# A change to a kernel

A Trainium2 kernel in raw Bass. Each change is traced through the code before it is run; then its result is given, and at the end why.

## The inputs

The reference program's inputs, by name, type and shape:

~~~text
x: float32 [16, 64, 512]
ctx_1024: float32 [16, 1601, 512]
mask_1x1xSxS2_ik0: int32 [1, 1, 64, 1601]
L0_xattn_w_q: float32 [512, 512]
L0_xattn_w_k: float32 [512, 512]
L0_xattn_w_v: float32 [512, 512]
L0_xattn_w_o: float32 [512, 512]
L0_attn_w_qkv: float32 [512, 1536]
L0_attn_b_qkv: float32 [1536]
L0_attn_a_q: float32 [32, 16]
L0_attn_b_q: float32 [16, 32]
L0_attn_a_v: float32 [32, 16]
L0_attn_b_v: float32 [16, 32]
L0_attn_w_proj: float32 [512, 512]
L0_attn_b_proj: float32 [512]
L0_ffn_wg1: float32 [512, 128]
L0_ffn_bg1: float32 [128]
L0_ffn_wg2: float32 [128, 40]
L0_ffn_bg2: float32 [40]
L0_ffn_We: float32 [20, 512, 512]
L0_ffn_be: float32 [20, 512]
~~~

## The kernel

This version passes the check below. Parts that the changes do not touch are left out, as marked.

~~~python
import concourse.bass as bass
from concourse import mybir
from contextlib import ExitStack
class Tally:
    def __init__(self, sem):
        self.sem, self.n = sem, 0
    def on(self, ins):
        self.n += 1
        ins.then_inc(self.sem, 1)
        return ins
def perceiver(nc, t, out):
    f32, f32r, i32, u32 = mybir.dt.float32, mybir.dt.float32r, mybir.dt.int32, mybir.dt.uint32
    ALU, ACT, AX = mybir.AluOpType, mybir.ActivationFunctionType, mybir.AxisListType
# ... lines 14 to 20 stand in the diff
        def sem(name):
            return root.enter_context(nc.semaphore(name))
        def sb(name, shape, dt=f32, es=root):
            return es.enter_context(nc.sbuf_tensor(name, shape, dt))
        banks = root.enter_context(nc.psum_tensor("bank", [128, 8, 512], f32))
        pb = [banks[:, i, :] for i in range(8)]
        scores = banks[:, 4:8, 0:CW]
        turned, spreads = [banks[:, 3, 256 * j:256 * j + 256].rearrange("p (g q) -> p g q", g=4) for j in range(2)]
        scores2, turned2 = banks[:, 4:8, 0:256].rearrange("p j (t k) -> p j t k", t=4), banks[:, 4:8, 256:384].rearrange(
            "p (h b) (c q) -> p b h c q", b=2, c=2)
        cst = sb("cst", [128, 384])
        x_sb = sb("x_sb", [128, 8, D])
# ... lines 33 to 37 left out
        acc = sb("acc", [128, NB * 256 + 2 * NB * 8])
        acct = acc[:, 0:NB * 256].rearrange("p (b n) -> p b n", b=NB)
        nm, ls = [acc[:, NB * 256 + j * 128:NB * 256 + (j + 1) * 128].rearrange("p (b h) -> p b h", b=NB)
                  for j in range(2)]
        raw = sb("raw", [128, 2, 4, D])
        wh = [[sb(f"wh0{j}", [128, 4, D], f32r) for j in range(2)]]
        mbd = sb("mbd", [128, 2, 128])
        lasting = ExitStack()
        wk = [sb(f"wk{j}", [128, 4, D], f32r, lasting) for j in range(2)]
        wv = [sb(f"wv{j}", [128, 4, D], f32r, lasting) for j in range(2)]
        craw = sb("craw", [128, 4, CW], f32, lasting)
# ... lines 49 to 56 left out
        wo_in = sb("wo_in", [128, 4, D], f32, early_in)
# ... lines 58 to 61 left out
        kk = sb("kk", [128, 4, CW], f32, lasting)
        vv = sb("vv", [128, 4, D], f32, lasting)
        lora = vv[0:16, 0, :].rearrange("p (j n) -> p j n", j=4)
        nmn = sb("nmn", [128, 2, 8], f32, lasting)
        lsn = sb("lsn", [128, 2, 8], f32, lasting)
        cor = sb("cor", [128, 2, 8], f32, lasting)
        first = ExitStack()
        cm = sb("cm", [128, NC_], f32, first)
        fl = sb("fl", [128, 16], f32, first)
        rows = sb("rows", [128, 4], f32, first)
        fr = sb("fr", [NC_, 1], f32, first)
        frow = sb("frow", [1, 32], f32, first)
        xt = [sb(f"xt{j}", [128, 4, 512], f32r, first) for j in range(2)]
        xn = sb("xn", [128, 2, D], f32, first)
        first.close()
        second = ExitStack()
# ... lines 78 to 84 stand in the diff
        lasting.close()
        xu = [sb(f"xu{j}", [128, 4, T], f32r) for j in range(2)]
        wh.append([sb(f"wh1{j}", [128, 4, D], f32r) for j in range(2)])
        bro = sb("bro", [128, D + 4 * 4 + 40])
        g1 = [sb(f"g1{j}", [128, 4, 128], f32r) for j in range(2)]
        gw = sb("gw", [128, 24])
        nbias = sb("nbias", [128, 8])
        bl = sb("bl", [128, 8])
        bproj, bcol, bg2 = bro[:, 0:D], bro[:, D:D + 16], bro[:, D + 16:D + 36]
        mid = ExitStack()
        kT = sb("kT", [128, 4, T], f32, mid)
        wh.append([sb(f"wh2{j}", [128, 4, D], f32r, mid) for j in range(2)])
        v2 = sb("v2", [128, 8, D], f32, mid)
        q2 = sb("q2", [128, 4, T], f32, mid)
        p2b = sb("p2b", [128, 8, 2, 64], f32, mid)
        pt2 = raw[:, 1].rearrange("p k n -> p (k n)").rearrange("p (s t q) -> p s t q", s=2, t=8)
        mx2 = sb("mx2", [128, 2, 16], f32, mid)
        ls2 = sb("ls2", [128, 3, 16], f32, mid)
        wh.append([sb(f"wh3{j}", [128, 4, D], f32r, mid) for j in range(2)])
        mid.close()
        xm = sb("xm", [128, 2, D])
        hx = xm[:, :, :].rearrange("p j n -> p (j n)")
        be = sb("be", [128, D])
# ... lines 108 to 118 left out
        tab = sb("tab", [128, BLOCKS])
        tok = sb("tok", [128, BLOCKS], u32)
        m12 = sb("m12", [128, 2, 8, E])
        sel = mbd[:, :, :].rearrange("p j n -> p (j n)")[:, 0:8 * E].rearrange("p (i e) -> p i e", e=E)
# ... lines 123 to 135 left out
        wr = sb("wr", [128, 4, 4, D])
        xi = sb("xi", [128, X, D])
        xall = acc[:, 0:8 * D].rearrange("p (i n) -> p i n", i=8)
        blk_in = acc[:, 3200:3200 + 16 * BLOCKS].rearrange("p (j b) -> p j b", j=16)
        p2 = [xall[:, 6:8, :].rearrange("p i n -> p (i n)").rearrange("p (t b k) -> p t b k", t=8, b=2), p2b[:, :, :, :]]
        g1raw = xall[:, 5, :].rearrange("p (k n) -> p k n", k=4)
        yo = [xm[:, 0, :], xm[:, 1, :], hT[:, 0:D], hT[:, D:T]]
# ... lines 143 to 147 left out
        wraws = [raw[:, r] for r in range(2)] + [wr[:, r] for r in range(4)]
# ... lines 149 to 153 left out
        place1, iota, b128 = cs2[:, 360:376], cs2[:, 376:504], cs2[:, 504:504 + BLOCKS]
        no_place = cs2[:, 539:539 + BLOCKS]
        names = """d_cst d_x0 d_x1 d_ctx d_cap d_xn d_raw0 d_raw1 d_par
            v_own p_ids v_ids g_rstd v_mv v_var v_xn p_xt a_xt v_xt a_w v_w p_q a_q g_own g_zero
            a_ctx v_ctx p_k a_k v_k p_v a_v p_s v_max a_exp v_pt d_sh p_pv v_o v_cap v_cor a_cor v_rl g_pn v_dg p_dg  v_lora s_bar
            a_h v_h g_h p_o v_x1 s_redo v_r g_r g_ln a_nx p_n a_n v_n2 p_wl a_wl v_wl p_bl v_bl p_qd a_qd v_qd
            p_kT a_kT p_v2 a_v2 a_w2 v_w2 g_we g_xb p_sc v_sm a_e2 v_rl2 g_p2 p_t2 a_t2 p_a2 a_h2 v_h2 p_pj v_x2 p_n2 a_n2
            d_g1 d_gate a_g1 v_g1 p_g1 a_gelu p_lg v_lg a_le v_pre p_cnt v_orep v_tab p_tab v_tok v_ji
            g_gt v_sg p_gT a_gT p_be v_y g_xi a_we v_we a_wx v_wx p_xo a_xo v_xo p_y a_y v_out d_out
            """.split()
        S = {n: sem(n) for n in names}
        d_we = [sem(f"d_we{i}") for i in range(R)]
        d_xi = [sem(f"d_xi{i}") for i in range(X)]
        d_yo = [sem(f"d_yo{i}") for i in range(4)]
        d_ga = [sem(f"d_ga{i}") for i in range(8)]
# ... lines 169 to 175 stand in the diff
            return pe.matmul(o, lhs[1], rhs[0], start=False, stop=stop)
        def turn4(pe, bank, of, n=128):
            for k in range(4):
                last = pe.transpose(bank[0:n, k * 128:(k + 1) * 128], of(k), ident)
            return last
        def kview(bank):
            return bank[:, :].rearrange("p (k n) -> p k n", k=4)
        def made(n):
            return 25 * (n // 8) + (0, 4, 7, 10, 13, 16, 19, 22)[n % 8]
        def shared(n):
            return CW * (n % 8 + 1) % 128
        def tile_columns(v, k, j):
# ... lines 188 to 192 left out
        def frame(p8):
            return pp[:, D * p8 + PW:D * p8 + D]
        def weight_columns(n, p8, i4):
            c = D * p8 + PW - CW * (n % 8) % 128 + 128 * i4
            return pp[:, c:c + 128]
        uses = [("q", m) for m in range(4)] + [("k", g) for g in range(4)] + [("q", 4 + m) for m in range(4)]
        for n in range(16 * NC_):
            uses += [("k", 4 * n + g) for g in range(4) if n] + [("v", j) for j in range(made(n), made(n + 1))]
            if n == NB - 1:
                uses += [("e", i) for i in range(EARLY)]
        use_of = {use: n for n, use in enumerate(uses)}
        def read_by(what, i):
            if what == "k":
                return S["v_k" if i % 2 else "a_k"], i // 2 + 1
            return S[{"q": "a_q", "v": "a_v", "e": "v_x1"}[what]], i + 1
# ... lines 208 to 214 left out
        def tensor(pe):
# ... lines 216 to 233 left out
            def k_part(n, g):
                c = columns(n)
                pe.wait_ge(S["v_w"], 2)
                pe.wait_ge(S["v_ctx"], n + 1)
                for ready in freed("k", 4 * n + g):
                    pe.wait_ge(*ready)
                for k in range(4):
                    last = mm3(pe, at("k", 4 * n + g)[:, 0:CW], [w[:, k, g * 128:(g + 1) * 128] for w in wk],
                               [chi[:, k, c], clo[:, k, c]], k == 0, k == 3)
                last.then_inc(S["p_k"], 1)
            def v_part(n, j):
                pe.wait_ge(S["v_w"], 3)
                if j % 25 % 3 == 0 and j % 25 not in (0, 24):
                    pe.wait_ge(S["v_ctx"], n + 2)
# ... lines 248 to 253 left out
            def s_part(n, half):
# ... lines 255 to 258 left out
                if 2 * n + half:
                    pe.wait_ge(S["v_max"], 8 * n + 4 * half)
# ... lines 261 to 263 left out
                for c in range(2):
                    for j in range(4):
                        r = slice(32 * j, 32 * j + 32)
                        last = pe.matmul(scores[64 * c:64 * c + 64, j, :], qc[r, 2 * half + c, 64 * b:64 * b + 64],
                                         kk[r, 2 * half + c, :], start=True, stop=True)
                        if c:
                            last.then_inc(S["p_s"], 1)
            def pv_part(n, half):
                if half == 0:
                    pe.wait_ge(S["d_sh"], 256 * (n + 1))
                    pe.wait_ge(S["a_v"], made(n + 1))
                    if n:
                        pe.wait_ge(S["v_o"], n)
# ... lines 277 to 285 left out
            def spread(n):
                pe.wait_ge(S["v_o"], n)
                for p8 in range(8):
                    half, j = divmod(p8, 4)
                    pe.wait_ge(S["v_dg"], 8 * (n - 16) + p8 + 1)
                    for c in range(2):
                        last = pe.matmul(spreads[32 * j:32 * j + 32, 2 * half + c, :], one32[:, :],
                                         zero[:, 64 * c:64 * c + 64], start=True, stop=True)
                    last.then_inc(S["p_dg"], 1)
            def out_product(i):
                for k in range(4):
                    last = mm3(pe, at("e", i)[:, :], [early(v, i)[:, k, :] for v in oh],
                               [v[:, k, :] for v in wh[0]], k == 0, k == 3)
                return last
            def early_out(i):
                pe.wait_ge(S["v_h"], i + 1)
# ... lines 302 to 313 stand in the diff
                    values = list(range(made(n), made(n + 1)))
                    if n:
                        for g in range(3):
                            k_part(n, g)
                    s_part(n, 0)
                    if n:
                        k_part(n, 3)
                    v_part(n, values[0])
                    s_part(n, 1)
                    v_part(n, values[1])
                    if old:
                        pv_part(n - 1, 0)
                        pv_part(n - 1, 1)
                    if old and seg:
                        spread(n - 1)
                    for j in values[2:]:
                        v_part(n, j)
                last = 16 * seg + NB - 1
                if not seg:
                    for i in range(EARLY):
                        early_out(i)
                for half in range(2):
# ... lines 336 to 341 stand in the diff
            pe.matmul(pb[7][0:1, 0:10], fr[:, :], cst[0:NC_, 128:138], start=True, stop=True).then_inc(S["p_ids"], 1)
            turn_x(2)
            turn_x(3)
            pe.wait_ge(S["d_par"], 16)
            pe.wait_ge(S["v_ids"], 3)
            for j in range(2):
                last = pe.matmul(pb[7][:, j * 128:(j + 1) * 128], lora[:, 2 * j, :], lora[:, 2 * j + 1, :], start=True,
                                 stop=True)
            last.then_inc(S["p_ids"], 1)
            queries(0)
            turn_x(4)
            turn_x(5)
            k_part(0, 0)
            k_part(0, 1)
            turn_x(6)
            turn_x(7)
            k_part(0, 2)
            k_part(0, 3)
            queries(1)
            pe.wait_ge(S["v_ids"], 5)
            count = pe.value_load(ids[0:1, 5:6], min_val=1, max_val=5)
            cross(0)
            guards = []
            for seg in range(1, NC_):
                guards.append(pe.If(count > seg))
                guards[-1].__enter__()
                cross(seg)
            while guards:
                if len(guards) == 1:
# ... lines 371 to 382 stand in the diff
                               [v[:, k, hf * 512:(hf + 1) * 512] for v in xu], k == 0, k == 3)
                return last
            def project(i, w, bank):
                for k in range(4):
                    last = mm3(pe, bank[:, :], [v[:, k, i * 128:(i + 1) * 128] for v in xu],
                               [v[:, k, :] for v in w], k == 0, k == 3)
                return last
            def out_tile(i):
# ... lines 391 to 397 stand in the diff
                pe.wait_ge(S["a_nx"], i + 1)
                if i >= 2:
                    pe.wait_ge(S["v_n2"], i - 1)
                elif i == 1:
                    pe.wait_ge(S["v_wl"], 1)
                turn4(pe, pb[3 + i % 2], lambda k: xall[:, i, k * 128:(k + 1) * 128]).then_inc(S["p_n"], 1)
            def queries2(hf, m):
                pe.wait_ge(S["v_n2"], 4 * hf + 4)
                pe.wait_ge(S["v_wl"], 4)
                pe.wait_ge(*before("qd", 4 * hf + m))
                feature_major(m, hf, wh[1], pb[bank_of("qd", 4 * hf + m)]).then_inc(S["p_qd"], 1)
            def keys2(hf, m):
                pe.wait_ge(S["v_w2"], 1)
                pe.wait_ge(*before("kT", 4 * hf + m))
                feature_major(m, hf, wh[2], pb[bank_of("kT", 4 * hf + m)]).then_inc(S["p_kT"], 1)
            def values2(i):
# ... lines 414 to 425 stand in the diff
            pe.wait_ge(S["d_par"], 32)
            pe.wait_ge(S["v_wl"], 4)
            for c in range(8):
                last = pe.matmul(pb[6][:, c:c + 1], mbd[:, c // 4, :], bcol[:, c + c // 4 * 4:c + c // 4 * 4 + 1],
                                 start=True, stop=True)
            last.then_inc(S["p_bl"], 1)
            out_tile(6)
            turn_norm(2)
            turn_norm(3)
            out_tile(7)
            for m in range(4):
                queries2(0, m)
# ... lines 438 to 447 stand in the diff
                if i:
                    pe.wait_ge(S["v_sm"], 2 * i)
                if i % 4 == 0:
                    pe.wait_ge(S["a_qd"], 6 if i else 2)
                    pe.wait_ge(S["v_qd"], 2)
                    pe.wait_ge(S["a_kT"], i + 4)
                if i >= 3:
                    pe.wait_ge(S["v_h2"], i - 2)
                for half in range(2):
                    for b2 in range(2):
                        for c in range(2):
# ... lines 459 to 490 left out
            def dense(what, i):
# ... lines 492 to 497 left out
                elif what == "pj":
# ... lines 499 to 501 left out
                    project(i, wh[0], pb[bank_of("pj", i)]).then_inc(S["p_pj"], 1)
                elif what == "n2":
# ... lines 504 to 507 left out
                    turn4(pe, pb[bank_of("n2", i)], lambda k: xall[:, i, k * 128:(k + 1) * 128]).then_inc(S["p_n2"], 1)
# ... lines 509 to 518 left out
            def gate_part(i, c):
                for k in range(4):
                    last = mm3(pe, pb[bank_of("g1", i)][:, c], [w[:, k, :] for w in g1],
# ... lines 522 to 551 left out
            def turn_tokens(n):
                if n >= LAST:
                    return
                pe.wait_ge(d_xi[n % X], 16 * (n // X + 1))
                if n >= 2:
                    pe.wait_ge(S["v_xo"], n - 1)
                turn4(pe, pb[5 + n % 2], lambda k: xi[:, n % X, k * 128:(k + 1) * 128]).then_inc(S["p_xo"], 1)
# ... lines 559 to 610 left out
        ring = [("o", i) for i in range(EARLY, 8)] + [("qd", m) for m in range(4)]
        ring += [use for m in range(4) for use in (("wl", 4 + m), ("kT", m))] + [("qd", 4)]
        place = [(("wl", k), 4 + k) for k in range(4)] + [(use, n % 3) for n, use in enumerate(ring)]
# ... lines 614 to 617 left out
        done = {"wl": ("v_wl", 0), "o": ("v_x1", 0), "kT": ("a_kT", 0), "v2": ("a_v2", 0),
                "pj": ("v_x2", 0), "n2": ("v_n2", 8), "g1": ("a_gelu", 0)}
        def bank_of(what, i):
            return bank[what, i]
# ... lines 622 to 626 left out
        def before(what, i):
# ... lines 628 to 631 left out
            return S["s_bar"], BARRIER
# ... lines 633 to 640 left out
        def scalar(act):
# ... lines 642 to 646 left out
            def out_weight_hi():
                act.wait_ge(S["p_q"], 8)
                act.wait_ge(d_raw[0], 48)
# ... lines 650 to 655 left out
            def context(n):
# ... lines 657 to 659 left out
                if n % 2 and shared(n):
                    copy(chi[:, :, LEAD - shared(n):LEAD], craw[:, :, CW - shared(n):CW])
                copy(chi[:, :, columns(n)], craw[:, :, :]).then_inc(S["a_ctx"], 1)
            def k_part(n, g):
                act.wait_ge(S["p_k"], 4 * n + g + 1)
                if n:
                    act.wait_ge(S["p_s"], 8 * (n - 1) + 4 * (g // 2) + 4)
                copy(kk[:, g, :], at("k", 4 * n + g)[:, 0:CW]).then_inc(S["a_k"], 1)
# ... lines 668 to 674 left out
            def redo():
                act.drain().then_inc(S["s_redo"], 1)
                for i in range(EARLY):
                    act.wait_ge(S["s_redo"], REDONE + 4 * i)
                    early_hi(i).then_inc(S["s_redo"], 1)
# ... lines 680 to 686 left out
            def exps(n, seg, g):
                b, s = n - 16 * seg, n % 2
                for p8 in (2 * g, 2 * g + 1):
                    bias = nmn[:, s, p8:p8 + 1] if seg else nm[:, b, p8:p8 + 1]
                    total = lsn[:, s, p8:p8 + 1] if seg else ls[:, b, p8:p8 + 1]
                    act.wait_ge(S["v_max"], 8 * n + p8 + 1)
# ... lines 693 to 698 left out
            def cross(seg):
                for n in range(16 * seg, 16 * seg + NB):
# ... lines 701 to 703 left out
                    if n:
                        k_part(n, 0)
                    if n + 1 < 16 * seg + NB:
                        context(n + 1)
                    if n:
                        k_part(n, 2)
# ... lines 710 to 719 left out
                    if not seg and 0 <= n - SPLIT < 2:
                        act.wait_ge(S["v_w"], 4)
                        act.wait_ge(S["v_o"], 2 * (n - SPLIT) + 2)
                        early_hi(n - SPLIT).then_inc(S["a_h"], 1)
                if not seg:
                    for i in range(2, EARLY):
                        act.wait_ge(S["v_o"], 2 * i + 2)
                        act.wait_ge(S["p_o"], i - 1)
                        early_hi(i).then_inc(S["a_h"], 1)
            weight_hi(wh[0], raw[:, 0], (d_raw[0], 16))
# ... lines 730 to 732 left out
            weight_hi(wk, raw[:, 1], (d_raw[1], 16))
            weight_hi(wv, raw[:, 0], (d_raw[0], 32))
# ... lines 735 to 737 left out
            k_part(0, 0)
            turn_x(6)
            turn_x(7)
            k_part(0, 2)
# ... lines 742 to 755 left out
            act.wait_ge(S["s_bar"], BARRIER)
            def weight_lora(j, k):
                act.wait_ge(S["p_wl"], 4 * j + k + 1)
                copy(wh[1 + 2 * j][0][:, k, :], pb[bank_of("wl", 4 * j + k)][:, :]).then_inc(S["a_wl"], 1)
            def queries2(hf, m):
                act.wait_ge(S["p_qd"], 4 * hf + m + 1)
                act.wait_ge(S["v_bl"], 1)
                act.activation(q2[:, m, hf * 512:(hf + 1) * 512], pb[bank_of("qd", 4 * hf + m)][:, :], ACT.Identity,
                               bias=bl[:, m:m + 1]).then_inc(S["a_qd"], 1)
            def keys2(hf, m):
                act.wait_ge(S["p_kT"], 4 * hf + m + 1)
                act.activation(kT[:, m, hf * 512:(hf + 1) * 512], pb[bank_of("kT", 4 * hf + m)][:, :], ACT.Identity,
                               bias=bcol[:, 4 + m:5 + m]).then_inc(S["a_kT"], 1)
            def first_hi(i):
                dst = xu[0][:, :, i * 128:(i + 1) * 128].rearrange("p c (b q) -> p c b q", b=2)
                copy(dst, acct[:, 2 * i:2 * i + 2, :].rearrange("p b (c q) -> p c b q", c=4)).then_inc(S["a_h"], 1)
# ... lines 772 to 782 left out
            for i in range(EARLY, 8):
                first_hi(i)
            weight_lora(0, 0)
            weight_lora(0, 1)
            norm(0, 0, xall[:, 0, :])
            norm(1, 1, xall[:, 1, :])
            weight_lora(0, 2)
            weight_lora(0, 3)
# ... lines 791 to 799 left out
            act.wait_ge(d_raw[0], 64)
            copy(wh[2][0][:, :, :], raw[:, 0]).then_inc(S["a_w2"], 1)
# ... lines 802 to 806 left out
            for m in range(4):
                if m == 2:
                    act.wait_ge(d_raw[0], 80)
                    copy(wh[0][0][:, :, :], raw[:, 0]).then_inc(S["a_w2"], 1)
                weight_lora(1, m)
                keys2(0, m)
            queries2(1, 0)
            def values2(i):
                act.wait_ge(S["p_v2"], i + 1)
                copy(v2[:, i, :], pb[bank_of("v2", i)][:, :]).then_inc(S["a_v2"], 1)
            def we_hi(n):
                act.wait_ge(d_we[n % R], 16 * (n // R + 1))
# ... lines 819 to 826 left out
                copy(wsplit[n % 3][0], wraws[n % R]).then_inc(S["a_we"] if n < E else S["a_wx"], 1)
            def gelu(hf):
# ... lines 829 to 831 left out
                act.activation(hx[:, hf * 512:(hf + 1) * 512], pb[bank_of("g1", hf)][:, :], ACT.Gelu,
                               bias=gw[:, 20:21]).then_inc(S["a_gelu"], 1)
            def beside_read(uses):
                for what, i in uses:
# ... lines 836 to 841 left out
                    elif what == "n2":
                        act.wait_ge(S["p_n2"], i + 1)
                        copy(xu[0][:, :, i * 128:(i + 1) * 128], kview(pb[bank_of("n2", i)])).then_inc(S["a_n2"], 1)
# ... lines 845 to 848 left out
            for step in range(STEPS):
# ... lines 850 to 855 left out
                if 0 <= step - 1 < 8:
                    i = step - 1
                    for h in range(2):
# ... lines 859 to 861 left out
                        else:
                            act.wait_ge(S["p_wl"], 8)
# ... lines 864 to 930 left out
        def vector(dve):
# ... lines 932 to 971 left out
            def context(n):
                dve.wait_ge(S["a_ctx"], n + 1)
                c = columns(n)
                if n % 2 and shared(n):
                    ahead = slice(LEAD - shared(n), LEAD)
                    rest(clo[:, :, ahead], craw[:, :, CW - shared(n):CW], chi[:, :, ahead])
                rest(clo[:, :, c], craw[:, :, :], chi[:, :, c]).then_inc(S["v_ctx"], 1)
# ... lines 979 to 984 left out
            def k_part(n, g):
                dve.wait_ge(S["p_k"], 4 * n + g + 1)
                if n:
                    dve.wait_ge(S["p_s"], 8 * (n - 1) + 4 * (g // 2) + 4)
                dve.tensor_copy(kk[:, g, :], at("k", 4 * n + g)[:, 0:CW]).then_inc(S["v_k"], 1)
            def share(n, g, seg):
                b, s, c = n % 16, n % 2, slice(2 * g, 2 * g + 2)
                dve.wait_ge(S["a_exp"], 8 * n + 2 * g + 2)
                if seg:
                    dve.wait_ge(S["a_cor"], 4 * (n - 16) + g + 1)
                    own.on(dve.tensor_copy(nm[:, b, c], nmn[:, s, c]))
                    own.on(dve.tensor_tensor(cor[:, s, c], cor[:, s, c], ls[:, b, c], ALU.mult))
                    dve.wait_ge(own.sem, own.n)
                    own.on(dve.tensor_tensor(ls[:, b, c], lsn[:, s, c], cor[:, s, c], ALU.add))
                    dve.wait_ge(own.sem, own.n)
                dve.reciprocal(rl[:, s, c], ls[:, b, c]).then_inc(S["v_rl"], 1)
                if seg:
                    dve.wait_ge(S["v_rl"], 4 * n + g + 1)
                    own.on(dve.tensor_tensor(cor[:, s, c], cor[:, s, c], rl[:, s, c], ALU.mult))
                    dve.wait_ge(own.sem, own.n)
            def by_four(v):
                return v.rearrange("p (g q) -> p g q", g=4)
            def o_first(n):
                dve.wait_ge(S["p_pv"], 2 * n + 2)
                dve.tensor_copy(by_four(acct[:, n, :]), turned).then_inc(S["v_o"], 1)
            def o_more(n, b):
# ... lines 1011 to 1021 left out
                dve.tensor_tensor(by_four(acct[:, b, :]), by_four(acct[:, b, :]), turned, ALU.add).then_inc(S["v_o"], 1)
            def early_lo(i):
                hi, lo = [early(v, i).rearrange("p c (b q) -> p c b q", b=2) for v in oh]
                return rest(lo, acct[:, 2 * i:2 * i + 2, :].rearrange("p b (c q) -> p c b q", c=4), hi)
            def early_add(i):
                return dve.tensor_tensor(x_sb[:, i, :], x_sb[:, i, :], at("e", i)[:, :], ALU.add)
            def redo():
                dve.drain().then_inc(S["s_redo"], 1)
                for i in range(EARLY):
                    dve.wait_ge(S["s_redo"], REDONE + 4 * i + 1)
                    early_lo(i).then_inc(S["s_redo"], 1)
                    dve.wait_ge(S["s_redo"], REDONE + 4 * i + 3)
                    early_add(i).then_inc(S["s_redo"], 1)
            def turn(n, p8):
                half, j = divmod(p8, 4)
                dve.wait_ge(S["g_pn"], 8 * n + p8 + 1)
                if n and p8 == 0:
                    dve.wait_ge(S["d_sh"], 256 * n)
                c = D * p8 + PW - CW * (n % 8) % 128
                dve.transpose(square[:, :, :, 32 * p8:32 * p8 + 32].rearrange("p o i x -> p i o x"),
                              pp[:, c:c + 512].rearrange("p (i o x) -> p i o x", i=4, o=4)).then_inc(S["v_pt"], 1)
            def maxima(n, seg, g):
                b, s = n - 16 * seg, n % 2
                for p8 in (2 * g, 2 * g + 1):
                    dve.wait_ge(S["p_s"], 8 * n + p8 + 1)
# ... lines 1047 to 1049 left out
                    dve.tensor_tensor_reduce(
                        out=frame(p8), in0=scores[:, p8 % 4, :], in1=cap[:, :], scale=-1.0,
                        scalar=nm[:, b, p8:p8 + 1] if seg else 3e38, op0=ALU.add, op1=ALU.min,
                        accum_out=nmn[:, s, p8:p8 + 1] if seg else nm[:, b, p8:p8 + 1]).then_inc(S["v_max"], 1)
                if seg:
                    c = slice(2 * g, 2 * g + 2)
                    dve.wait_ge(S["v_max"], 8 * n + 2 * g + 2)
                    dve.tensor_tensor(cor[:, s, c], nmn[:, s, c], nm[:, b, c], ALU.subtract).then_inc(S["v_cor"], 1)
            def cross(seg):
                first, last = 16 * seg, 16 * seg + NB - 1
                if seg:
                    context(first)
                    make_cap(seg)
                for n in range(first, last + 1):
                    old = n > first
# ... lines 1065 to 1074 stand in the diff
                        context(1)
                    share(n, 0, seg)
# ... lines 1077 to 1094 stand in the diff
                    if not seg and 0 <= n - 1 - SPLIT < 2:
                        dve.wait_ge(S["a_h"], n - SPLIT)
                        early_lo(n - 1 - SPLIT).then_inc(S["v_h"], 1)
# ... lines 1098 to 1109 stand in the diff
                    o_more(last, NB - 1)
                else:
                    o_first(last)
            dve.memset(fl[:, 0:1], 1.0)
            dve.wait_ge(d_x[0], 16)
            for i in range(4):
                own.on(bn(i))
            variance(0, 4)
            dve.wait_ge(S["d_cap"], 32)
            dve.tensor_reduce(cm[:, :], mska, AX.X, ALU.max, apply_absolute_value=True).then_inc(S["v_cap"], 1)
            dve.wait_ge(S["v_cap"], 1)
            own.on(dve.tensor_scalar(cm[:, :], cm[:, :], 0.0, None, ALU.not_equal))
            dve.wait_ge(own.sem, own.n)
            own.on(dve.tensor_reduce(rows[:, 0:1], cm[:, :], AX.X, ALU.max))
# ... lines 1124 to 1131 left out
            weight_lo(wh[0], raw[:, 0], 1)
            dve.wait_ge(S["p_ids"], 1)
            dve.tensor_reduce(fr[:, :], pb[7][0:NC_, 0:128], AX.X, ALU.max).then_inc(S["v_ids"], 1)
# ... lines 1135 to 1142 left out
            weight_lo(wk, raw[:, 1], 2)
# ... lines 1144 to 1152 left out
            weight_lo(wv, raw[:, 0], 3)
            make_cap(0)
            dve.wait_ge(S["p_ids"], 3)
            for j in range(2):
                own.on(dve.tensor_tensor(mbd[:, j, :], pb[7][:, j * 128:(j + 1) * 128], cst[:, 256:384], ALU.mult))
            dve.wait_ge(own.sem, own.n)
            for j in range(2):
                dve.tensor_tensor(mbd[:, j, :], mbd[:, j, :], ident, ALU.add).then_inc(S["v_lora"], 1)
# ... lines 1161 to 1164 left out
            k_part(0, 1)
            turn_x(6)
            turn_x(7)
            k_part(0, 3)
# ... lines 1169 to 1181 left out
            dve.wait_ge(S["s_bar"], BARRIER)
            own = Tally(S["v_mv"])
            def stat(i):
                own.on(dve.bn_stats(stats[:, i, :], x_sb[:, i, :]))
                dve.wait_ge(own.sem, own.n)
                own.on(dve.bn_aggr(mv[:, i, :], stats[:, i, :]))
                dve.wait_ge(own.sem, own.n)
                own.on(dve.tensor_scalar(rstd[:, i:i + 1], mv[:, i:i + 1, 1], EPS, None, ALU.add))
                dve.tensor_scalar(nbias[:, i:i + 1], mv[:, i:i + 1, 0], -1.0, None, ALU.mult).then_inc(S["v_r"], 1)
            def first_lo(i):
                dve.wait_ge(S["a_h"], i + 1)
                hi, lo = [v[:, :, i * 128:(i + 1) * 128].rearrange("p c (b q) -> p c b q", b=2) for v in xu]
                rest(lo, acct[:, 2 * i:2 * i + 2, :].rearrange("p b (c q) -> p c b q", c=4), hi).then_inc(S["v_h"], 1)
            def weight_lora(j, k):
                dve.wait_ge(S["a_wl"], 4 * j + k + 1)
                w = wh[1 + 2 * j]
                rest(w[1][:, k, :], pb[bank_of("wl", 4 * j + k)][:, :], w[0][:, k, :]).then_inc(S["v_wl"], 1)
            def queries2(hf, m):
                dve.wait_ge(S["p_qd"], 4 * hf + m + 1)
                dve.wait_ge(S["v_bl"], 1)
                dve.tensor_scalar(q2[:, m, hf * 512:(hf + 1) * 512], pb[bank_of("qd", 4 * hf + m)][:, :],
                                  bl[:, m:m + 1], None, ALU.add).then_inc(S["v_qd"], 1)
            def norm_lo(i):
                dve.wait_ge(S["a_n"], i + 1)
                c = slice(i * 128, (i + 1) * 128)
                rest(xu[1][:, :, c], kview(pb[3 + i % 2]), xu[0][:, :, c]).then_inc(S["v_n2"], 1)
            def weight2(j, n):
                dve.wait_ge(S["a_w2"], n)
                rest(wh[j][1][:, :, :], raw[:, 0], wh[j][0][:, :, :]).then_inc(S["v_w2"], 1)
            def out_add(i):
                dve.wait_ge(S["p_o"], i + 1)
# ... lines 1213 to 1219 stand in the diff
            weight_lora(0, 0)
            weight_lora(0, 1)
            stat(2)
# ... lines 1223 to 1229 stand in the diff
            dve.wait_ge(S["p_bl"], 1)
            dve.tensor_copy(bl[:, :], pb[6][:, 0:8]).then_inc(S["v_bl"], 1)
            out_add(6)
            norm_lo(2)
            norm_lo(3)
            out_add(7)
            norm_lo(4)
            norm_lo(5)
            weight2(2, 1)
            queries2(0, 1)
            norm_lo(6)
            norm_lo(7)
            queries2(0, 3)
            for k in range(4):
                weight_lora(1, k)
                if k == 2:
                    weight2(0, 2)
            def a_softmax(i):
                s = i % 2
                dve.wait_ge(S["p_sc"], i + 1)
                own.on(dve.tensor_reduce(mx2[:, s, :].rearrange("p (j t) -> p j t", j=4), scores2, AX.X, ALU.max))
# ... lines 1251 to 1258 left out
            def norm2_lo(uses):
                for what, i in uses:
                    if what == "n2":
                        c = slice(i * 128, (i + 1) * 128)
                        dve.wait_ge(S["a_n2"], i + 1)
                        rest(xu[1][:, :, c], kview(pb[bank_of("n2", i)]), xu[0][:, :, c]).then_inc(S["v_n2"], 1)
            for step in range(STEPS):
# ... lines 1266 to 1268 left out
                for i in range(8):
                    if add_at[i] == step:
                        dve.wait_ge(S["g_xb"], i + 1)
                        dve.wait_ge(S["p_pj"], i + 1)
                        dve.tensor_tensor(x_sb[:, i, :], x_sb[:, i, :], pb[bank_of("pj", i)][:, :],
                                          ALU.add).then_inc(S["v_x2"], 1)
                        dve.wait_ge(S["v_x2"], i + 1)
                        stat(i)
                if step < 8:
# ... lines 1278 to 1281 left out
                    own.on(dve.tensor_reduce(ls2[:, i % 3, :], p2[i % 2].rearrange("p t b k -> p (t b) k"), AX.X,
# ... lines 1283 to 1299 left out
            def we_lo(n):
                dve.wait_ge(S["a_we"] if n < E else S["a_wx"], n + 1 if n < E else n - E + 1)
                for k in range(4):
                    ins = dve.tensor_tensor(wsplit[n % 3][1][:, k, :], wraws[n % R][:, k, :],
# ... lines 1304 to 1325 left out
            dve.tensor_reduce(pre[:, 8, :], sel[:, :, :].rearrange("p i e -> p e i"), AX.X,
# ... lines 1327 to 1343 left out
            chain(dve.tensor_reduce(sm[0:E, 9:10], sm[0:E, 0:7], AX.X, ALU.add))
# ... lines 1345 to 1349 left out
            chain(dve.tensor_reduce(sg[:, :], pr[:, :, :], AX.X, ALU.add))
# ... lines 1351 to 1363 left out
            chain(dve.tensor_reduce(sf[:, :, :], sm2[:, :, :, :], AX.X, ALU.add))
# ... lines 1365 to 1370 left out
            for c in range(2):
                js, many = slice(8 * c, 8 * c + 8), [128, 8, BLOCKS]
# ... lines 1373 to 1377 left out
                dve.tensor_tensor(put_in[c][:, :, 0:BLOCKS], blk_in[:, js, :],
# ... lines 1379 to 1381 left out
            chain(dve.tensor_reduce(jf[:, 0:15], jc[:, :, :], AX.X, ALU.add))
# ... lines 1383 to 1385 left out
            chain(dve.scalar_tensor_tensor(out=tab[:, :], in0=pb[3][:, 0:BLOCKS], scalar=0.0, in1=no_place,
                                           op0=ALU.is_equal, op1=ALU.mult))
            chain(dve.scalar_tensor_tensor(out=tab[:, :], in0=pb[3][:, 0:BLOCKS], scalar=-1.0, in1=tab[:, :],
# ... lines 1389 to 1431 left out
        def gpsimd(pool):
# ... lines 1433 to 1442 left out
            def redo():
                pool.drain().then_inc(S["s_redo"], 1)
            def cross(seg):
                for n in range(16 * seg, 16 * seg + NB):
# ... lines 1447 to 1453 left out
            alone(pool.memset(pp[:, 0:8 * D].rearrange("p (t c) -> p t c", t=8)[:, :, 0:PW], 0.0))
            alone(pool.memset(pp[:, 8 * D:8 * D + PW], 0.0))
# ... lines 1456 to 1468 left out
            pool.wait_ge(S["s_bar"], BARRIER)
            def first_lo(i):
                pool.wait_ge(S["a_h"], i + 1)
                hi, lo = [v[:, :, i * 128:(i + 1) * 128].rearrange("p c (b q) -> p c b q", b=2) for v in xu]
                pool.tensor_tensor(lo, acct[:, 2 * i:2 * i + 2, :].rearrange("p b (c q) -> p c b q", c=4),
                                   hi.bitcast(f32), ALU.subtract).then_inc(S["g_h"], 1)
# ... lines 1475 to 1480 left out
            first_lo(5)
            factors(0, 0)
            factors(1, 1)
            first_lo(7)
# ... lines 1485 to 1523 left out
            def load_tokens(n):
                if n >= X:
                    pool.wait_ge(S["p_xo"], n - X + 1)
                pool.indirect_dma_start(out=xi[:, n % X, :], out_offset=None, in_=t["xn"][:, :],
                                        in_offset=bass.IndirectOffsetOnAxis(ap=tok[:, n:n + 1], axis=0),
                                        bounds_check=2 * T + BLOCKS - 1, oob_is_err=False).then_inc(d_xi[n % X], 16)
            def block_of(n):
                if n + X - 1 <= E:
                    load_tokens(n + X - 1)
                elif n + X - 1 < LAST:
                    with pool.If(more > n + X - 2 - E):
                        load_tokens(n + X - 1)
                pool.wait_ge(S["a_y"], n + 1)
                pool.indirect_dma_start(out=t["ys"][:, :],
                                        out_offset=bass.IndirectOffsetOnAxis(ap=tok[:, n:n + 1], axis=0),
                                        in_=yo[n % 4], in_offset=None, bounds_check=2 * T + BLOCKS - 1,
# ... lines 1540 to 1543 left out
            for n in range(X - 1):
# ... lines 1545 to 1553 left out
        def sync(sp):
# ... lines 1555 to 1561 left out
            sp.dma_start(raw[:, 0], t["wq"]).then_inc(d_raw[0], 16)
            sp.wait_ge(d_x[0], 16)
            sp.dma_start(craw[:, :, :], t["ctx"][0, 0]).then_inc(S["d_ctx"], 16)
            sp.wait_ge(S["d_cap"], 32)
            sp.dma_start(raw[:, 1], t["wk"]).then_inc(d_raw[1], 16)
# ... lines 1567 to 1569 left out
            def context(n, b, chunk):
                sp.wait_ge(S["v_ctx"], n)
                if n < NB:
                    sp.dma_start(craw[:, :, :], t["ctx"][b, 0]).then_inc(S["d_ctx"], 16)
                else:
                    sp.dma_start(craw[:, :, :], t["ctx"][b, bass.ds(chunk, 1)].rearrange(
                        "a p k n -> (a p) k n")).then_inc(S["d_ctx"], 16)
            def load_cap(chunk, seg):
                sp.wait_ge(S["v_max"], 128 * seg)
                sp.wait_ge(S["p_pv"], 32 * seg)
                for h in range(2):
                    sp.dma_start(mski[64 * h:64 * h + 64],
                                 t["mask"][bass.ds(chunk, 1)].rearrange("a q k -> (a q) k")).then_inc(S["d_cap"], 16)
                sp.dma_start(excl[:, :], t["excl"][bass.ds(chunk, 1)].rearrange(
                    "a q k -> (a q) k")).then_inc(S["d_cap"], 16)
            def shuffle(n):
                sp.wait_ge(S["v_pt"], 8 * n + 8)
                if n:
                    sp.wait_ge(S["p_pv"], 2 * n)
                for a in range(4):
                    for to in range(4):
                        sp.dma_start(pt[32 * to:32 * to + 32, a],
                                     square[32 * a:32 * a + 32, to]).then_inc(S["d_sh"], 16)
# ... lines 1593 to 1599 stand in the diff
                context(first + 1, 1, chunk)
                if seg == 0:
                    sp.wait_ge(S["v_w"], 3)
                    sp.dma_start(wo_in[:, :, :], t["wo"]).then_inc(d_raw[0], 16)
                for n in range(first, last + 1):
                    if n > first:
# ... lines 1606 to 1611 stand in the diff
            sp.dma_start(excl[:, :], t["excl"][0]).then_inc(S["d_cap"], 16)
            sp.wait_ge(S["v_w"], 1)
            sp.dma_start(raw[:, 0], t["wv"]).then_inc(d_raw[0], 16)
            sp.wait_ge(S["v_ids"], 5)
            count = sp.value_load(ids[0:1, 5:6], min_val=1, max_val=5)
            cross(0, 0)
            guards = []
            for seg in range(1, NC_):
                guards.append(sp.If(count > seg))
                guards[-1].__enter__()
                cross(seg, chunk_of(seg))
            while guards:
                if len(guards) == 1:
# ... lines 1625 to 1632 stand in the diff
            sp.dma_start(bro[:, :], t["bro"]).then_inc(S["d_par"], 16)
            sp.dma_start(gw[:, :], t["wg2"]).then_inc(S["d_g1"], 16)
            sp.wait_ge(S["p_wl"], 4)
            sp.dma_start(raw[:, 1], t["w2v"]).then_inc(d_raw[1], 16)
            sp.wait_ge(S["v_w2"], 1)
            sp.dma_start(raw[:, 0], t["wproj"]).then_inc(d_raw[0], 16)
            def load_weight(n):
                if n >= LAST:
                    return
                r = n % R
                if n == 0:
                    sp.wait_ge(S["v_w2"], 2)
                elif n < 6:
                    sp.wait_ge(S["p_a2"], 8)
                elif n < R:
                    sp.wait_ge(S["p_tab"], 1)
                    sp.wait_ge(d_xi[1], 16)
                else:
                    we_split(sp, n - R) if n - R < E else sp.wait_ge(S["v_wx"], n - R - E + 1)
# ... lines 1652 to 1675 left out
            sp.dma_start(t["xn"][2 * T:2 * T + BLOCKS, :], xi[0:BLOCKS, 0, :]).then_inc(S["d_xn"], 16)
            for n in (R, 6, 7, R + 1, R + 2):
# ... lines 1678 to 1686 left out
            def block_of(n):
                if n:
                    if_more(n + 2 + R - E, load_weight, n + 2 + R)
# ... lines 1690 to 1720 left out
def kernel(**inputs):
# ... lines 1722 to 1726 left out
    NC, CW, K = 5, 400, 1601
# ... lines 1728 to 1767 left out
    arrays = {
# ... lines 1769 to 1780 left out
        "w2q": kmajor(wqkv[:, 0:512].T),
# ... lines 1782 to 1802 left out
~~~

## The check

Each version is built for the chip and then run in the instruction-level simulator with its race detector on. The run must end, and the outputs must be finite and agree with the reference within bounds. A version can fail by a data race, a semaphore race, a deadlock, NaN or inf, wrong values, a read of memory that it has not written, or a refusal by the build. The simulator fills memory that was never written with NaN and refuses most reads of bytes that still belong to an earlier tile. The race detector takes semaphore waits and drains, with what follows from them, as order. Queue order serves between TensorE's matmuls and transposes, except in the row-tile case below; on another engine it does not order a compute instruction's write after an earlier compute instruction's read, whatever the distance. It also counts as data races, when nothing orders them, two engines on one PSUM bank and 32-partition quadrant, reads included; two matmuls from different row tiles of one tiling mode into one bank and quadrant; and two Pool instructions in which different Q7 cores both read or both write the same 16 partitions, the cores being counted from each operand's start partition. A wait on an engine's compute instruction covers its earlier compute instructions. Most reads of SBUF or PSUM bytes last written under another tensor's name are refused, padding included.

## Change 1, to the kernel above

~~~diff
--- before.py
+++ after.py
@@ -14,7 +14,7 @@
     NB, D, T, CW, PW, NC_, E, X8 = 16, 512, 1024, 400, 112, 5, 20, 15
     EPS = 1e-5
     SCALE = 32.0 ** -0.5
-    R, X, EARLY, SPLIT, BLOCKS = 8, 11, 4, 9, 35
+    R, X, EARLY, SPLIT, BLOCKS = 8, 11, 5, 9, 35
     LAST, LEAD = E + X8, 96
     root = ExitStack()
     with root:
@@ -78,7 +78,9 @@
         pp = sb("pp", [128, 8 * D + PW], f32, second)
         pt = sb("pt", [128, 4, 4, 256], f32, second)
         square = raw[:, :].rearrange("p j k n -> p (j k n)").rearrange("p (o i x) -> p o i x", o=4, i=4)
-        w2q_in = pp[:, 0:4 * D].rearrange("p (k n) -> p k n", k=4)
+        w2q_again = pp[:, 0:4 * D].rearrange("p (k n) -> p k n", k=4)
+        w2q_in = [craw[:, :, :].rearrange("p k n -> p (k n)")[:, 0:3 * D].rearrange("p (k n) -> p k n", k=3),
+                  kk[:, :, :].rearrange("p k n -> p (k n)")[:, 0:D]]
         excl = pt[:, 3, 2:4].rearrange("p a c -> p (a c)")[:, 512 - CW:512]
         rl = sb("rl", [128, 2, 8], f32, second)
         second.close()
@@ -169,7 +171,7 @@
         d_x = (S["d_x0"], S["d_x1"])
         d_raw = (S["d_raw0"], S["d_raw1"])
         BARRIER = 5
-        REDONE = BARRIER + 16
+        REDONE = BARRIER + 32
         def mm3(pe, o, lhs, rhs, start, stop):
             pe.matmul(o, lhs[0], rhs[0], start=start, stop=False)
             pe.matmul(o, lhs[0], rhs[1], start=False, stop=False)
@@ -302,12 +304,19 @@
                 for ready in freed("e", i):
                     pe.wait_ge(*ready)
                 out_product(i).then_inc(S["p_o"], 1)
+            def fold(j, k, w):
+                for g in range(4):
+                    last = pe.matmul(pb[bank_of("wl", 4 * j + k)][:, g * 128:(g + 1) * 128],
+                                     w(g)[:, k * 128:(k + 1) * 128], mbd[:, j, :], start=True, stop=True)
+                return last
             def redo():
                 pe.drain().then_inc(S["s_redo"], 1)
                 for i in range(EARLY):
                     pe.wait_ge(S["s_redo"], REDONE + 4 * i + 2)
                     out_product(i).then_inc(S["s_redo"], 1)
                 pe.wait_ge(S["s_redo"], REDONE + 4 * EARLY)
+                for k in range(4):
+                    fold(0, k, lambda g: w2q_again[:, g])
             def cross(seg):
                 for n in range(16 * seg, 16 * seg + NB):
                     old = n > 16 * seg
@@ -336,6 +345,11 @@
                     pv_part(last, half)
                 if seg:
                     spread(last)
+                else:
+                    pe.wait_ge(S["v_max"], 8 * NB)
+                    pe.wait_ge(d_raw[1], 48)
+                    for k in range(4):
+                        fold(0, k, lambda g: w2q_in[0][:, g] if g < 3 else w2q_in[1]).then_inc(S["p_wl"], 1)
             turn_x(0)
             turn_x(1)
             pe.wait_ge(S["v_ids"], 2)
@@ -371,12 +385,8 @@
                     redo()
                 guards.pop().__exit__(None, None, None)
             pe.drain().then_inc(S["s_bar"], 1)
-            def weight_lora(j, k):
-                for g in range(4):
-                    last = pe.matmul(pb[bank_of("wl", 4 * j + k)][:, g * 128:(g + 1) * 128],
-                                     (raw[:, 1] if j else w2q_in)[:, g, k * 128:(k + 1) * 128], mbd[:, j, :], start=True,
-                                     stop=True)
-                last.then_inc(S["p_wl"], 1)
+            def weight_lora(k):
+                fold(1, k, lambda g: raw[:, 1, g]).then_inc(S["p_wl"], 1)
             def feature_major(m, hf, w, bank):
                 for k in range(4):
                     last = mm3(pe, bank[:, :], [v[:, k, m * 128:(m + 1) * 128] for v in w],
@@ -391,7 +401,7 @@
                 if i % 2:
                     pe.wait_ge(S["g_h"], i // 2 - 1)
                 else:
-                    pe.wait_ge(S["v_h"], EARLY + i // 2 - 1)
+                    pe.wait_ge(S["v_h"], EARLY + 1)
                 pe.wait_ge(*before("o", i))
                 project(i, wh[0], pb[bank_of("o", i)]).then_inc(S["p_o"], 1)
             def turn_norm(i):
@@ -414,12 +424,7 @@
                 pe.wait_ge(S["v_wl"], 8)
                 pe.wait_ge(*before("v2", i))
                 project(i, wh[3], pb[bank_of("v2", i)]).then_inc(S["p_v2"], 1)
-            pe.wait_ge(S["v_o"], NB)
-            pe.wait_ge(d_raw[1], 32)
-            for k in range(4):
-                weight_lora(0, k)
             pe.wait_ge(S["s_bar"], BARRIER)
-            out_tile(4)
             out_tile(5)
             turn_norm(0)
             turn_norm(1)
@@ -438,10 +443,10 @@
                 if m < 2:
                     turn_norm(4 + 2 * m)
                     turn_norm(5 + 2 * m)
-            pe.wait_ge(d_raw[1], 48)
+            pe.wait_ge(d_raw[1], 64)
             for m in range(4):
                 pe.wait_ge(*before("wl", 4 + m))
-                weight_lora(1, m)
+                weight_lora(m)
                 keys2(0, m)
             queries2(1, 0)
             def a_scores(i):
@@ -1065,10 +1070,10 @@
                     if old:
                         for p8 in (5, 6, 7):
                             turn(n - 1, p8)
+                    if n:
+                        k_part(n, 1)
                     if n < last and n:
                         context(n + 1)
-                    if n:
-                        k_part(n, 1)
                     maxima(n, seg, 0)
                     maxima(n, seg, 1)
                     if n == 0:
@@ -1077,18 +1082,18 @@
                     if n:
                         k_part(n, 3)
                     share(n, 1, seg)
-                    turn(n, 0)
-                    turn(n, 1)
                     maxima(n, seg, 2)
                     maxima(n, seg, 3)
+                    turn(n, 0)
+                    share(n, 2, seg)
+                    turn(n, 1)
+                    share(n, 3, seg)
                     turn(n, 2)
-                    share(n, 2, seg)
-                    turn(n, 3)
-                    share(n, 3, seg)
                     if old and seg:
                         o_more(n - 1, n - 1 - first)
                     elif old:
                         o_first(n - 1)
+                    turn(n, 3)
                     turn(n, 4)
                     if n == 1:
                         out_weight_lo()
@@ -1098,12 +1103,10 @@
                 for p8 in (5, 6, 7):
                     turn(last, p8)
                 if not seg:
-                    for i in range(2):
-                        dve.wait_ge(S["a_h"], i + 3)
-                        early_lo(i + 2).then_inc(S["v_h"], 1)
-                        dve.wait_ge(S["p_o"], i + 1)
-                        early_add(i).then_inc(S["v_x1"], 1)
-                    for i in range(2, EARLY):
+                    for i in range(EARLY):
+                        if i + 2 < EARLY:
+                            dve.wait_ge(S["a_h"], i + 3)
+                            early_lo(i + 2).then_inc(S["v_h"], 1)
                         dve.wait_ge(S["p_o"], i + 1)
                         early_add(i).then_inc(S["v_x1"], 1)
                 if seg:
@@ -1213,7 +1216,6 @@
                 dve.tensor_tensor(x_sb[:, i, :], x_sb[:, i, :], pb[bank_of("o", i)][:, :], ALU.add).then_inc(S["v_x1"], 1)
                 dve.wait_ge(S["v_x1"], i + 1)
                 stat(i)
-            first_lo(4)
             stat(0)
             stat(1)
             first_lo(6)
@@ -1223,7 +1225,7 @@
             stat(3)
             weight_lora(0, 2)
             weight_lora(0, 3)
-            out_add(4)
+            stat(4)
             out_add(5)
             norm_lo(0)
             norm_lo(1)
@@ -1593,7 +1595,7 @@
             def cross(seg, chunk):
                 first, last = 16 * seg, 16 * seg + NB - 1
                 if seg == 1:
-                    sp.wait_ge(S["p_o"], EARLY)
+                    sp.wait_ge(S["p_wl"], 4)
                 if seg:
                     context(first, 0, chunk)
                     load_cap(chunk, seg)
@@ -1606,6 +1608,11 @@
                         shuffle(n - 1)
                     if n + 2 <= last:
                         context(n + 2, n + 2 - first, chunk)
+                if not seg:
+                    sp.wait_ge(S["v_ctx"], NB)
+                    sp.dma_start(w2q_in[0], t["w2q"][:, 0:3]).then_inc(d_raw[1], 16)
+                    sp.wait_ge(S["p_s"], 8 * NB)
+                    sp.dma_start(w2q_in[1], t["w2q"][:, 3]).then_inc(d_raw[1], 16)
                 shuffle(last)
             for h in range(2):
                 sp.dma_start(mski[64 * h:64 * h + 64], t["mask"][0]).then_inc(S["d_cap"], 16)
@@ -1625,8 +1632,8 @@
                     sp.drain().then_inc(S["s_redo"], 1)
                     sp.wait_ge(S["s_redo"], BARRIER)
                     sp.dma_start(x_sb[:, 0:EARLY, :], xv[0:EARLY].rearrange("i p d -> p i d")).then_inc(S["s_redo"], 16)
+                    sp.dma_start(w2q_again, t["w2q"]).then_inc(S["s_redo"], 16)
                 guards.pop().__exit__(None, None, None)
-            sp.dma_start(w2q_in, t["w2q"]).then_inc(d_raw[1], 16)
             sp.drain().then_inc(S["s_bar"], 1)
             sp.wait_ge(S["s_bar"], BARRIER)
             sp.dma_start(raw[:, 0], t["w2k"]).then_inc(d_raw[0], 16)
~~~

### Trace

1. Hunks in diff order.
   - `EARLY` goes from 4 to 5.
   - `w2q_again` is a view of `pp`. `w2q_in` becomes 3×512 columns of `craw` plus 512 columns of `kk`.
   - `REDONE` is `BARRIER + 32`.
   - PE gains `fold`, which for `j` = 0 writes banks 4 to 7 from `mbd`. It is called at the end of `redo` and at the end of `cross(0)`, where it increments `p_wl`. The late `weight_lora(0, k)`, its `v_o` and `d_raw[1]` 32 waits and `out_tile(4)` go.
   - `out_tile` waits for `v_h` at `EARLY + 1`, and `w2v` is awaited at `d_raw[1]` 64.
   - DVE: `k_part(n, 1)` moves before `context(n + 1)`, turns move behind `maxima` 2 and 3 and `o_first`, the early tail becomes one loop, `first_lo(4)` goes, and `out_add(4)` becomes `stat(4)`.
   - SP: seg 1 waits for `p_wl` 4, two w2q loads join `cross(0)`, and one joins the redo.

2. Shapes. `craw` and `kk` are [128,4,400], or 1600 columns flat. The views take 0:1536 and 0:512, both inside. `t["w2q"][:, 0:3]` is [128,3,512] and `t["w2q"][:, 3]` is [128,512], matching. `fold` takes [128,128] f32 slices on 128 rows and writes 4×128 = 512 columns, one bank. The Trainium skill's PSUM page caps a matmul output at one bank of 512 fp32, so this is legal.

3. Can the w2q load overwrite `craw` while it is read? SP waits for `v_ctx` at `NB` = 16. DVE increments that at each `rest(clo...)` from `craw`, n = 0..15, and each first waits for `a_ctx` n+1, so both readers have finished. The three planes are then written under the name `craw`, and PE reads them under that name.

4. Can the load overwrite `kk` early? SP waits for `p_s` at 128. Each `s_part` gives four increments, eight per n, so 128 is the last c=1, j=3 matmul of n=15. The TensorE page says matmuls complete in program order, so every reader of `kk` is done. Its writers were awaited before those score matmuls.

5. Counts of `d_raw[1]`: wk gives 16, and the two loads 32 and 48. PE waits for 48, the total, so overlap between the two DMAs cannot satisfy it early. `w2v` gives 64, and the changed wait names 64.

6. `mbd` for the early fold: `v_lora` is not awaited beside it. PE does wait for `v_max` 128, a later DVE increment that covers the `mbd` writes. The removed `v_o` wait is therefore not needed for that.

7. Banks 4 to 7 at the early fold: does anybody still read scores? `tensor_tensor_reduce` reads them and increments `v_max`; 128 is p8=7 of n=15. The row-tiled score matmuls are ordered too, since DVE waited for `p_s` before each reduction. `pv_part` uses `turned` in bank 3, apart from the fold.

8. Next writer of those banks when count > 1: `s_part(16, 0)` in 32-row tiles, after a 128-row fold. Queue order alone may not serve. PE `k_part(16, g)` waits for `v_ctx` 17, which needs `a_ctx` 17, hence the context load, and SP issues that only after `p_wl` 4. The fold has finished by then. The same wait protects `craw`, and `p_k` protects `kk` because its increments follow the fold on PE.

9. The removed `p_o` wait on SP: `p_wl` 4 follows all five `p_o` increments on PE, so it covers them.

10. Could SP's new waits deadlock? They precede `shuffle(15)`. `p_s` 128 needs `v_max` 124, produced by `maxima(15, ...)`, which needs scores and not shuffle 15. `context(15)` runs on DVE at n=14, after its load was issued at SP n=13. Then `shuffle(15)` feeds `pv_part(15)`, and only then does the fold run. No cycle appears.

11. Early tail, EARLY=5. DVE i=0: `a_h` 3, lo 2, `p_o` 1, add 0. i=1: `a_h` 4, lo 3, `p_o` 2, add 1. i=2: `a_h` 5, which Act gives after `v_o` 10 and `p_o` 3; PE's tile 2 needs only `v_h` 3, given at i=0. Then lo 4, `v_h` 5, add 2. i=3 and 4 only add. If tile 4 reuses tile 2's operand slot, Act's `p_o` 3 protects it, and DVE follows through `a_h`. The definitions of `early` and `oh` are left out. `("e", 4)` joins `uses`, and `read_by` gives `v_x1` 5, which `early_add(4)` produces.

12. DVE main loop, n=1: `k_part(1, 1)` needs `p_k` 6; PE needs `v_ctx` 2 for it, from `context(1)` at n=0. It does not need `context(2)`. The middle n behave alike. `maxima` 2 and 3 write frames 4 to 7 while turn 0 is pending. Its window ends at most at column 512+112, before frame 1, so it touches neither. `turn(n-1, 4..7)` have already issued; any wait in the left-out lines of `maxima` on them is met. `share(n, 2)` needs `a_exp` 8n+6, which needs `v_max` 8n+6, now earlier.

13. `o_first(n-1)` before `turn(n, 3)`: `pv_part(n-1)` needs `d_sh` 256n, which needs `v_pt` 8n, all before this trip. PE reaches it after `s_part(n, 1)`, and that needs `v_max` 8n+4, already given. For n=15 this is `v_pt` 120, also given.

14. Redo: five drains give `s_redo` 5, then two DMAs reach 37 = `REDONE`. Act, DVE, PE and DVE take +1 to +4 per tile, ending at 57. PE waits for `REDONE + 20` = 57 and folds from `pp`, loaded under `pp` after all drains. This restores the banks that later segments overwrote; `p_wl` stays at 4. The drain into `s_bar` follows the fold, so Act reads finished banks.

15. After the barrier: `a_h` is 5, then `first_hi` 5, 6, 7 gives 6 to 8. `first_lo(5)` waits for 6 and `first_lo(6)` for 7. `v_h` is 5, then 6; `out_tile(6)` waits for 6. `g_h` waits are 1 and 2 for tiles 5 and 7. `stat` order stays 0,1,2,3,4,5, so `v_r` keeps its numbers. `out_add(5)` makes `v_x1` 6. x tile 4 was added before DVE's drain.

16. Ring: 16 entries now. o5,o6,o7 take banks 0,1,2; q0..q3 take 0,1,2,0; wl4 1, kT0 2, wl5 0, and q4 ends at 0. Predecessors such as kT1 on wl4 and kT3 on wl6 are read in time: DVE reads wl6 before `weight2(0, 2)`, and Act splits that weight before its own wl6. The placement after q4 and the body of `before` are left out.

17. Weighing: the riskiest access is the w2q load into live `craw` and `kk` and its overwrite in seg 1. `v_ctx` 16, `p_s` 128 and SP's `p_wl` 4 close it. The counters agree on both the count = 1 and count > 1 paths. What remains is the unseen slot and bank tables that depend on `EARLY`. The forecast is that the version passes.

Verdict before the run: it passes the check (chance of passing: 77 in 100).

### Result

The version passed the check. It also gave the right result on a Trainium2 chip.

## Why change 1 passed

A near version read memory that it had not written, or went out of bounds:

~~~text
RuntimeError: Attempt to read data for sbuf tensor nbias (id: 55) accessed memory that's potentially conflicting with
  - clo (line 24, 
~~~

From that version to this one:

~~~diff
--- before.py
+++ after.py
@@ -1226,4 +1226,5 @@
             weight_lora(0, 2)
             weight_lora(0, 3)
+            stat(4)
             out_add(5)
             norm_lo(0)
~~~

`EARLY` = 5 moves the residual add of tile 4 into `cross(0)`, as `early_add(4)`. The old `out_add(4)` did two jobs: the add, and then `stat(i)`. Removing it would also remove the writes of column 4 of `mv`, `rstd` and `nbias`. The added `stat(4)` keeps them. In it, `dve.tensor_scalar(nbias[:, i:i + 1], ...)` writes `nbias[:, 4:5]` and increments `v_r`, so `stat(5)` inside `out_add(5)` still makes the sixth increment.

The near version lacks exactly this line. `nbias` is allocated after `lasting.close()`, and its message says that the bytes read still conflict with `clo`. So a read of `nbias` met bytes never written under that name, likely column 4. The message names neither the column nor the reader. The reader is likely the first normalisation of tile 4, whose body is left out. A `v_r` count cannot protect it: without `stat(4)`, the fifth increment comes from `stat(5)`, which writes column 5.

The deciding rule is the checker's refusal of bytes last written under another tensor's name, shown by the message. That column 4 has no other writer before its first read follows from the code. The early w2q loads hold by `v_ctx` 16, `p_s` 128 and SP's wait for `p_wl` 4.

The trace in hindsight. The forecast was right. Step 15 decided the place that the near version breaks: "`stat` order stays 0,1,2,3,4,5, so `v_r` keeps its numbers". It counted increments and did not name column 4 of `nbias` or its former owner, so it reached this risk only in part. Steps 3, 4, 8 and 9 closed the early w2q loads and their overwrite.

One detail of step 13 is false: the turns behind `v_pt` 8n are not all before this trip, since `turn(n - 1, p8)` for p8 = 5, 6, 7 runs at the start of trip n. They still precede `o_first(n - 1)` on DVE, so its conclusion stands. Step 11 left `early` and `oh` unseen and step 16 left `before` and the later placement unseen; the pass shows no fault there in the run made. Step 4's claim that the writers of `kk` were awaited before the score matmuls rests on left-out lines of `s_part`. Step 12 leans on left-out lines of `maxima`.

To carry over. When a tile's work moves into an earlier phase and its old combined call is removed, list every per-tile column that the call wrote, not only its semaphore counts. Check that each column is still written under its own name before its first read.
